# A change to a kernel

A Trainium2 kernel in raw Bass. Each change is traced through the code before it is run; then its result is given, and at the end why.

## The inputs

From the reference program:

~~~python
kernel_name = 'mk_conv_attn_hybrid_d2_conv_nchw128_r2_0a0b21'
~~~

The reference program's inputs, by name, type and shape:

~~~text
x: float32 [8, 64, 32, 32]
L0_conv_w_off1: float32 [18, 64, 3, 3]
L0_conv_b_off1: float32 [18]
L0_conv_w_dc1: float32 [64, 64, 3, 3]
L0_conv_g1: float32 [64]
L0_conv_beta1: float32 [64]
L0_conv_m1: float32 [64]
L0_conv_v1: float32 [64]
L0_conv_w_off2: float32 [18, 64, 3, 3]
L0_conv_b_off2: float32 [18]
L0_conv_w_dc2: float32 [64, 64, 3, 3]
L0_conv_g2: float32 [64]
L0_conv_beta2: float32 [64]
L0_conv_m2: float32 [64]
L0_conv_v2: float32 [64]
L1_attn_Wq: float32 [512, 64]
L1_attn_Wk: float32 [512, 64]
L1_attn_Wv: float32 [512, 64]
L1_attn_Wu: float32 [64, 512]
L1_attn_bu: float32 [64]
L1_ffn_gate_w: float32 [32, 64]
L1_ffn_gate_b: float32 [32]
L1_ffn_weight1: float32 [32, 65, 256]
L1_ffn_weight2: float32 [32, 257, 64]
~~~

## The kernel

This version passes the check below. Parts that the changes do not touch are left out, as marked.

~~~python
import concourse.bass as bass
from concourse import mybir
from contextlib import ExitStack
import numpy as np
F32 = mybir.dt.float32
F16 = mybir.dt.float16
BF16 = mybir.dt.bfloat16
I32 = mybir.dt.int32
U16 = mybir.dt.uint16
ALU = mybir.AluOpType
ACT = mybir.ActivationFunctionType
AX = mybir.AxisListType
NIMG, C, H, W = 8, 64, 32, 32
PAIRS = NIMG // 2
P = 128
PIX = H * W
TAPS = 9
NOFF = 2 * TAPS
PADR, PADC = 1, 1
HP, WP = H + 2 * PADR, W + 2 * PADC
BANK = 512
EPS_BN = 1e-5
REACHES = [2, 2]
NLOAD = 16 * 9
HALVES, HALF_ROWS = 2, H // 2
TILE_ROWS, TILE_COLS = 4, 8
# ... lines 27 to 39 stand in the diff
class Conv:
    pass
def coords(n):
    tile_row, tap = divmod(n, TAPS)
    return [("x", tap, tile_row), ("y", tap, tile_row)]
FIRST_WEIGHTED = [("w", ky, part, 0) for ky in range(3) for part in range(2)][0:5]
FIRST_COORDS = [("x", tap, -1) for tap in range(3)] + coords(0) + coords(1) + [("x", tap, -1) for tap in range(3, 6)]
AHEAD = 2
STEP_WEIGHTED = {0: (2, 1, 0), 4: (0, 0, 1), 5: (0, 1, 1), 6: (1, 0, 1), 7: (1, 1, 1), 8: (2, 0, 1)}
def step_items(tile_row, tap):
    items = coords(TAPS * tile_row + tap + AHEAD)
    if tap in STEP_WEIGHTED:
        ky, part, later = STEP_WEIGHTED[tap]
        items.append(("w", ky, part, tile_row + later))
    return items
BEFORE_LOOP = len(FIRST_WEIGHTED) + len(FIRST_COORDS)
PER_ROW = sum(len(step_items(0, tap)) for tap in range(TAPS))
ITEMS = FIRST_WEIGHTED + FIRST_COORDS + [
    item for tile_row in range(TR) for tap in range(TAPS) for item in step_items(tile_row, tap)]
EMPTIED_AT = {item: k + 1 for k, item in enumerate(ITEMS)}
assert PER_ROW % 2 == 0
def slot_banks(m, k):
    return m.ps[:, FIRST_BANK + 2 * (k % 2):FIRST_BANK + 2 * (k % 2) + 2, :]
def window(cv):
    return TILE_ROWS + 2 * cv.reach, TILE_COLS + 2 * cv.reach, 2 - cv.reach
def near_columns(cv, c, kx):
    _, cols, ahead = window(cv)
    at = TILE_COLS * c + ahead - 2 * kx
    first = max(at, 0)
# ... lines 69 to 139 stand in the diff
                pe.wait_ge(cv.added, i + (ADDED_FROM - 1))
                pe.wait_ge(cv.cleared, 1)
# ... lines 142 to 151 stand in the diff
            pe.wait_ge(cv.s_ready, i * (2 * TAPS) + (2 * t + 2))
            for col in range(TC):
                first, width, skip = near_columns(cv, col, kx)
                for j in range(4):
                    for g in range(2):
                        image = IMAGES[g][j]
                        out = m.ps[C * (image % 2):C * (image % 2) + C, image // 2, 0:OUT_ROWS * W].rearrange(
                            "p (r c) -> p r c", c=W)
                        at = col * window(cv)[1] + skip
                        last = nc.tensor.matmul(out[:, r0:r0 + n, first:first + width],
                                                m.yk[32 * j:32 * j + 32, ky, g, col, kx * C:(kx + 1) * C],
# ... lines 163 to 168 stand in the diff
def x_block(m, cv, tap, tile_row, first=0, n=TILE_ROWS):
    cols = TC * window(cv)[1]
    at = m.hx_near[:, tile_row % 2, tap, 0:TILE_ROWS * 2 * cols]
    return at.rearrange("p (r g n) -> p r g n", g=2, n=cols)[:, first:first + n, :, :]
def y_rows(m, cv, n):
    rows = window(cv)[0]
    return m.hy_near[:, n % HY_SLOTS, GUARD:GUARD + rows * 2 * W].rearrange("p (r g c) -> p r g c", g=2, c=W)
def weighted_act(nc, act, m, cv, k, ky, part):
    act.wait_ge(cv.filled, k + 1)
    nc.scalar.copy(m.yk[:, ky, :, 2 * part:2 * part + 2, :].rearrange("p g a n -> p g (a n)"),
                   slot_banks(m, k)[:, :, 0:384]).then_inc(cv.emptied, 1)
def columns_act(nc, act, m, cv, k, tap, tile_row):
    act.wait_ge(cv.filled, k + 1)
    n = 2 * cv.reach if tile_row < 0 else TILE_ROWS
    block = x_block(m, cv, tap, tile_row, TILE_ROWS - n, n).rearrange("p r g n -> p g r n")
    cols = TC * window(cv)[1]
    nc.scalar.activation(block, slot_banks(m, k)[:, :, 0:n * cols].rearrange("p g (r n) -> p g r n", n=cols), ACT.Abs
                         ).then_inc(cv.emptied, 1)
def rows_act(nc, act, m, cv, k, n):
    act.wait_ge(cv.filled, k + 1)
    if n >= HY_SLOTS:
        act.wait_ge(cv.s_ready, 2 * (n - HY_SLOTS) + 2)
    rows = window(cv)[0]
    nc.scalar.activation(y_rows(m, cv, n).rearrange("p r g c -> p g r c"),
                         slot_banks(m, k)[:, :, 0:rows * W].rearrange("p g (r c) -> p g r c", c=W), ACT.Abs,
                         bias=m.row_bias[:, n // TAPS:n // TAPS + 1]).then_inc(cv.emptied, 1)
# ... lines 195 to 206 left out
def out_rows(m, first, n):
    return m.ps[:, 0:PAIRS, first * W:(first + n) * W]
def sum_rows(m, first, n):
    return m.tokens[:, :, first * W:(first + n) * W]
def sampler_act(nc, act, m, cv):
    k = len(FIRST_WEIGHTED)
    for _ in FIRST_COORDS:
        item_act(nc, act, m, cv, k)
        k += 1
    for tile_row in range(TR):
        for t in range(TAPS):
            if t == 2 and tile_row >= 2:
                cv.rows_act(act, tile_row - 2)
            for kind, *_ in step_items(tile_row, t):
                if t == TAPS - 1 and kind == "w" and tile_row < TR - 1:
# ... lines 222 to 228 left out
def sampler_dve(nc, dve, m, cv):
    rows, cols, ahead = window(cv)
    old = 2 * cv.reach
    hat = (1.0, 1.0, ALU.min, ALU.subtract)
    def hats(n):
        tile_row, tap = divmod(n, TAPS)
        dve.wait_ge(cv.emptied, EMPTIED_AT["x", tap, tile_row])
        x = x_block(m, cv, tap, tile_row)
        nc.vector.tensor_scalar(x, x, *hat).then_inc(cv.hats, 1)
        dve.wait_ge(cv.emptied, EMPTIED_AT["y", tap, tile_row])
        y = y_rows(m, cv, n)
        nc.vector.tensor_scalar(y, y, *hat).then_inc(cv.hats, 1)
    def weights(n):
        tile_row, tap = divmod(n, TAPS)
# ... lines 243 to 245 left out
        for first, count, x in ((0, old, x_block(m, cv, tap, tile_row - 1, TILE_ROWS - old, old)),
                                (old, TILE_ROWS, x_block(m, cv, tap, tile_row))):
            y = m.hy_near[:, n % HY_SLOTS, GUARD + first * 2 * W + ahead - 2 * (tap % 3):]
            y = bass.AP(y.tensor, y.offset, [y.ap[0], [W, 2 * count], [TILE_COLS, TC], [1, cols]])
            dst = s_rows(m, cv, n)[:, first:first + count, :, :]
            nc.vector.tensor_tensor(dst.rearrange("p r g (a c) -> p (r g) a c", a=TC), y,
                                    x.rearrange("p r g (a c) -> p (r g) a c", a=TC), ALU.mult).then_inc(cv.s_ready, 1)
    nc.vector.tensor_copy(m.prime[:, 0:1], m.b_off[:, 0:1]).then_inc(cv.copied, COPIED_FROM)
    nc.vector.tensor_copy(m.prime[:, 1:2], m.b_off[:, 0:1]).then_inc(cv.added, ADDED_FROM)
    def first_hats(taps):
        for tap in taps:
            dve.wait_ge(cv.emptied, EMPTIED_AT["x", tap, -1])
            x = x_block(m, cv, tap, -1, TILE_ROWS - old, old)
# ... lines 259 to 262 left out
    for n in range(TR * TAPS):
        if n + 1 < TR * TAPS:
# ... lines 265 to 273 left out
                                    out_rows(m, 0, 2 * TILE_ROWS), ALU.add).then_inc(cv.added, 1)
            cv.rows_dve(dve, below - 1)
        weights(n)
    dve.wait_ge(cv.sampled, TR * TAPS)
    dve.wait_ge(cv.copied, COPIED_FROM + TR - 1)
    first = TILE_ROWS * (TR - 2)
    for pr in range(PAIRS):
        part = m.tokens[:, pr, first * W:H * W]
# ... lines 282 to 295 stand in the diff
    if count >= RING:
        pe.wait_ge(cv.all_emptied, count - RING + 2)
    for col in (2 * part, 2 * part + 1):
        for j in range(4):
            for g in range(2):
                image = IMAGES[g][j]
                rows = slice(C * (image % 2), C * (image % 2) + C)
                last = nc.tensor.matmul(
                    m.ps[32 * j:32 * j + 32, FIRST_BANK + (count + g) % RING, (col % 2) * 192:(col % 2) * 192 + 192],
                    m.tiled[rows, image // 2, tile_row, col, :], cv.w_dc[rows, 3 * ky:3 * ky + 3, :], start=True, stop=True, skip_group_check=True)
                if col % 2 and j == 3:
                    last.then_inc(cv.all_filled, 1)
def columns_all(nc, pe, m, cv, count, h, tap, col):
    pe.wait_ge(cv.all_emptied, count - RING + 2)
    for g in range(2):
        rows = group_rows(g, 1)
        nc.tensor.matmul(m.ps[:, FIRST_BANK + (count + g) % RING, :],
                         m.sel[rows, (TILE_COLS * col - 2 * (tap % 3) + 4) // 2, :],
                         m.off[rows, tap, HALF_ROWS * W * h:HALF_ROWS * W * (h + 1)],
                         start=True, stop=True, skip_group_check=True).then_inc(cv.all_filled, 1)
def rows_all(nc, pe, m, cv, count, h, tap, tile_row):
    pe.wait_ge(cv.all_emptied, count - RING + 2)
    for g in range(2):
        rows = group_rows(g, 0)
        nc.tensor.matmul(m.ps[:, FIRST_BANK + (count + g) % RING, :],
                         m.sel[rows, (TILE_ROWS * tile_row - 2 * (tap // 3) + 4) // 2, :],
                         m.off[rows, tap, HALF_ROWS * W * h:HALF_ROWS * W * (h + 1)],
                         start=True, stop=True, skip_group_check=True).then_inc(cv.all_filled, 1)
def clear_out(nc, pe, m, cv, h):
    for bank in range(PAIRS):
        if h:
            pe.wait_ge(cv.finished, bank + 1)
        nc.tensor.matmul(m.ps[:, bank, :], m.zeros[:, 0:P], m.zeros[:, :], start=True, stop=True,
                         skip_group_check=True)
def ring_bank(m, count):
    return m.ps[:, FIRST_BANK + count % RING, :]
def all_pe(nc, pe, m, cv):
    count, n = 0, 0
    pe.wait_ge(cv.tiled, TILED)
    pe.wait_ge(cv.emptied, len(FIRST_WEIGHTED))
    for half in range(HALVES):
        pe.wait_ge(cv.moved[half], MOVES)
    for h in range(HALVES):
        clear_out(nc, pe, m, cv, h)
        for tap in range(TAPS):
            ky, kx = divmod(tap, 3)
            if kx == 0:
                for tile_row in range(TR):
                    for part in range(2):
                        weighted_all(nc, pe, m, cv, count, tile_row, part, ky)
                        count += 2
            for col in range(TC):
                columns_all(nc, pe, m, cv, count, h, tap, col)
                count += 2
                for tile_row in range(TR):
# ... lines 351 to 354 left out
                    for j in range(4):
                        for g in range(2):
                            image = IMAGES[g][j]
                            last = nc.tensor.matmul(
                                m.ps[C * (image % 2):C * (image % 2) + C, image // 2, :],
                                m.y[32 * j:32 * j + 32, g, tile_row, col, kx * C:(kx + 1) * C],
                                m.s_all[32 * j:32 * j + 32, n % ALL_SLOTS, g, :],
                                start=False, stop=True, skip_group_check=True)
                    last.then_inc(cv.sampled, 1)
def all_act(nc, act, m, cv):
    count, n = 0, 0
    for h in range(HALVES):
        for tap in range(TAPS):
            if tap % 3 == 0:
                if n:
                    act.wait_ge(cv.sampled, n)
                for tile_row in range(TR):
                    for part in range(2):
                        for g in range(2):
                            act.wait_ge(cv.all_filled, count + 1)
                            dst = m.y[:, g, tile_row, 2 * part:2 * part + 2, :]
                            nc.scalar.copy(dst.rearrange("p a n -> p (a n)"), ring_bank(m, count)[:, 0:384]
                                           ).then_inc(cv.all_emptied, 1)
                            count += 1
            for col in range(TC):
# ... lines 380 to 385 left out
                for tile_row in range(TR):
# ... lines 387 to 398 left out
        for tap in range(TAPS):
# ... lines 400 to 422 left out
def offsets_pe(nc, pe, m, cv):
    if cv.k:
        pe.wait_ge(m.convs[0].done, PAIRS)
        for bank in range(4):
            nc.tensor.matmul(m.ps[:, bank, :], m.zeros[:, 0:P], m.zeros[:, :], start=True, stop=True,
                             skip_group_check=True)
    if cv.k == 0:
        for pr in range(PAIRS):
            pe.wait_ge(m.x_loaded[pr], 16)
    for half in range(HALVES):
        for t in range(TAPS):
            r0 = PADR - 1 + t // 3 + half * HALF_ROWS
            for j in range(4):
                for g in range(2):
                    image = IMAGES[g][j]
                    rows = slice(C * (image % 2), C * (image % 2) + C)
                    src = cv.src[rows, image // 2, :].rearrange("p (r c) -> p r c", c=WP)
# ... lines 440 to 444 left out
    pe.wait_ge(cv.staged, PAIRS)
    for k, (_, ky, part, _) in enumerate(FIRST_WEIGHTED):
        if k >= 2:
            pe.wait_ge(cv.emptied, k - 1)
# ... lines 449 to 476 left out
def tiles_pool(nc, pool, m, cv):
    for h in range(HALVES):
        for pr in range(PAIRS):
            src = cv.src[:, pr, :].rearrange("p (r c) -> p r c", c=WP)
            for col in range(TC):
                part = src[:, PADR + HALF_ROWS * h:PADR + HALF_ROWS * (h + 1),
# ... lines 483 to 486 left out
def offsets_sp(nc, sp, m, cv):
    for half in range(HALVES):
        for g in range(2):
            sp.wait_ge(cv.split, 3 * (2 * half + g + 1))
            for j in range(4):
                sp.dma_start(cv.scratch[half, g, :, j, :, :].rearrange("k t n -> t k n"),
                             m.parts[32 * j:32 * j + NOFF, 2 * half + g, :, :]).then_inc(cv.bounced[half][g], 16)
        for g in range(2):
            sp.wait_ge(cv.bounced[half][g], 64)
            for axis in range(2):
                r = 32 * (2 * g + axis)
                sp.dma_start(m.off[r:r + PARTS, :, half * BANK:(half + 1) * BANK],
                             cv.scratch[half, g, :, :, TAPS * axis:TAPS * (axis + 1), :].rearrange("k j t n -> (k j) t n")
                             ).then_inc(cv.moved[half], 16)
MOVES = 4 * 16
# ... lines 502 to 505 left out
KEYS = TQ + WINDOW
# ... lines 507 to 518 left out
    for pr in range(PAIRS):
# ... lines 520 to 528 left out
    for pr in range(PAIRS):
# ... lines 530 to 546 left out
    for stage in range(PAIRS + 1):
        if stage in beside:
            beside[stage]()
        pr = stage
# ... lines 551 to 556 left out
        pr = stage - 1
# ... lines 558 to 585 left out
    for pr in range(PAIRS):
# ... lines 587 to 592 left out
def norm_pool(nc, pool, m, ln):
    for pr in range(PAIRS):
        pool.wait_ge(ln.rstd_ready, pr + 1)
        x = ln.xt[pr].rearrange("p b (a c) -> p b a c", a=2)
        nc.gpsimd.tensor_tensor(x, x, ln.rstd[:, pr, :].rearrange("p (b a) -> p b a", a=2).unsqueeze(3).to_broadcast(
            [P, PIX // P, 2, C]), ALU.mult).then_inc(ln.scaled, 1)
TURN_AHEAD, SCORES_AHEAD, QUERIES_AHEAD = 1, 2, 3
ALL_BLOCKS = PAIRS * BLOCKS
def attention_pe(nc, pe, m, at):
# ... lines 602 to 604 left out
        first = WINDOW + b % BLOCKS * P
# ... lines 606 to 609 left out
    def scores(i, b):
# ... lines 611 to 614 left out
        for bank in range(2):
            nc.tensor.matmul(m.ps[:, 2 + bank, :], m.identity16[:, :], m.mask[:, :], start=True, stop=False,
                             skip_group_check=True)
        for j in range(TILES):
            for hg in range(HG):
                bank, first = divmod((j * HG + hg) * 2 * KEYS, BANK)
                last = nc.tensor.matmul(m.ps[:, 2 + bank, first:first + 2 * KEYS], at.g[:, b % 2, hg, j, :],
                                        at.pair_windows[:, b % 2, j, :, :], start=False, stop=True,
                                        skip_group_check=True)
# ... lines 624 to 649 left out
    def project_values(i, b):
# ... lines 651 to 653 left out
        for h in range(H4):
            for image in range(2):
                last = nc.tensor.matmul(m.ps[C * image:C * image + C, 7, (b % 2) * P:(b % 2 + 1) * P],
                                        at.b_heads[:, h, :], z[:, image, h, :, :], start=(h == 0), stop=(h == H4 - 1),
                                        skip_group_check=True)
# ... lines 659 to 668 left out
    for image in range(2):
# ... lines 670 to 713 left out
    for image in range(2):
# ... lines 715 to 724 left out
def attention_dve(nc, dve, m, at):
# ... lines 726 to 743 left out
    def keys(i, b):
# ... lines 745 to 747 left out
        for hg in range(HG):
            rows = slice(KEYS * hg, KEYS * hg + KEYS)
# ... lines 750 to 777 left out
        first = at.xh[:, b // BLOCKS, b % BLOCKS * P:b % BLOCKS * P + KEYS]
# ... lines 779 to 799 left out
EXPERTS, TOPK, HID = 32, 8, 256
GROUPS = NIMG * EXPERTS // P
PER_GROUP = NIMG // GROUPS
# ... lines 803 to 808 left out
def experts_pe(nc, pe, m, ex):
# ... lines 810 to 812 left out
        for half in range(2):
# ... lines 814 to 840 left out
        last = nc.tensor.transpose(m.ps[0:C, POOLED_TURNED, g * P:(g + 1) * P], ex.pooled_rows[:, g * C:(g + 1) * C],
                                   m.identity[:, :])
# ... lines 843 to 845 left out
    for e in range(EXPERTS):
        q, k = divmod(e, SIDE)
        last = nc.tensor.matmul(m.ps[ROWS * k:ROWS * (k + 1), HIDDEN_BANKS[q // 2], q % 2 * HID:(q % 2 + 1) * HID],
                                ex.pooled[0:C + 1, e, :], ex.w1[0:C + 1, e, :], start=True, stop=True,
                                skip_group_check=True)
# ... lines 851 to 854 left out
        for part in range(2 * MH):
# ... lines 856 to 862 left out
        for part in range(MH):
# ... lines 864 to 869 left out
        last = nc.tensor.transpose(m.ps[0:C, ANSWER_TURNED[q // 4], q % 4 * P:(q % 4 + 1) * P],
                                   ex.answer_rows[:, q * C:(q + 1) * C], m.identity[:, :])
# ... lines 872 to 874 left out
        last = nc.tensor.transpose(m.ps[:, ANSWERS, g * C:(g + 1) * C], ex.answer[0:C, g * P:(g + 1) * P],
                                   m.identity[0:C, 0:C])
    last.then_inc(ex.answers_in_psum, 1)
    pe.wait_ge(ex.answer_sb, 1)
    for pr in range(PAIRS):
        if pr >= 2:
            pe.wait_ge(ex.joined, 2 * (pr - 1))
        for half in range(2):
            for image in range(2):
                b = 2 * pr + image
                rows = slice(EXPERTS * (b % PER_GROUP), EXPERTS * (b % PER_GROUP + 1))
                last = nc.tensor.matmul(m.ps[C * image:C * image + C, 4 + 2 * (pr % 2) + half, :],
                                        ex.answers[rows, b // PER_GROUP, :],
                                        ex.pick[rows, b // PER_GROUP, half * BANK:(half + 1) * BANK],
                                        start=True, stop=True, skip_group_check=True)
            last.then_inc(ex.spread, 1)
def experts_act(nc, act, m, ex):
    def logits(g):
        act.wait_ge(ex.logits_in_psum, g + 1)
        for half in range(2):
            nc.scalar.activation(ex.pick[:, g, half * BANK:(half + 1) * BANK], m.ps[:, 4 * g + half, :],
# ... lines 896 to 916 left out
def experts_dve(nc, dve, m, ex):
# ... lines 918 to 955 left out
    for pr in range(PAIRS):
        for half in range(2):
            cols = slice(half * BANK, (half + 1) * BANK)
            dve.wait_ge(ex.spread, 2 * pr + half + 1)
            nc.vector.tensor_tensor(m.tokens[:, pr, cols], m.tokens[:, pr, cols],
                                    m.ps[:, 4 + 2 * (pr % 2) + half, :], ALU.add).then_inc(ex.joined, 1)
class Memory:
    pass
def program(nc, a, out):
    ctx = ExitStack()
    with ctx:
        def sb(name, shape, dt=F32):
            return ctx.enter_context(nc.sbuf_tensor(name, shape, dt))
        def sem(name):
            return ctx.enter_context(nc.semaphore(name))
        m = Memory()
        m.ps = ctx.enter_context(nc.psum_tensor("banks", [P, 8, BANK], F32))
        m.sel = sb("sel", [P, VERSIONS, P], F16)
        m.near_sel = sb("near_sel", [P, NEAR_VERSIONS, P], F16)
        m.identity = sb("identity", [P, P])
        m.tiled = sb("tiled", [P, PAIRS, TR, TC, TILE_ROWS * TILE_COLS])
        m.zeros = sb("zeros", [P, BANK], F16)
        hy_buffer = sb("hy", [P, 2 * 2 * (PIX + 2 * GUARD)])
        m.hy = hy_buffer[:, :].rearrange("p (s g n) -> p s g n", s=2, g=2)
        hy_room = BANK + 2 * GUARD
        m.hy_near = hy_buffer[:, 4 * BANK:4 * BANK + HY_SLOTS * hy_room].rearrange("p (s n) -> p s n", s=HY_SLOTS)
        y_buffer = sb("y", [P, 2 * TR * TC * 192 + 3072])
        m.y = y_buffer[:, 0:2 * TR * TC * 192].rearrange("p (g s c n) -> p g s c n", g=2, s=TR, c=TC)
# ... lines 984 to 990 stand in the diff
        m.tokens = sb("tokens", [P, PAIRS, PIX])
        bn = sb("bn", [P, 2, 4])
        bn_inv = sb("bn_inv", [P, 2])
        bn_shift = sb("bn_shift", [P, 2])
        bn_tmp = sb("bn_tmp", [P, 4])
        m.abs_max = sb("abs_max", [P, PAIRS + 1])
        m.off32 = hy_buffer[:, 0:4 * BANK].rearrange("p (b n) -> p b n", b=4)
        m.parts = m.tokens[:, 0:3, :].rearrange("p a n -> p (a n)").bitcast(BF16).rearrange(
            "p (b k n) -> p b k n", b=4, k=3)
        far = sb("far", [1, 6])
        far_flag = sb("far_flag", [1, 2], I32)
        m.b_off = sb("b_off", [P, 2])
        m.row_bias = sb("row_bias", [P, TR + 1])
        m.prime = sb("prime", [P, 2])
        eps_bn = sb("eps_bn", [P, 1])
        loaded = sem("loaded")
        prepared = sem("prepared")
        bn_sqrt = sem("bn_sqrt")
        bn_steps = sem("bn_steps")
# ... lines 1010 to 1018 stand in the diff
        for k in range(2):
            cv = Conv()
            cv.k = k
            cv.reach = REACHES[k]
            cv.w_dc_loaded = [(m.conv1_loaded, CONV1_LOADS), (loaded, NLOAD)][k]
            spare = k * ((PAIRS + 1) * (WINDOW + PIX) - PAIRS * HP * WP)
            place = sb(f"src{k}", [P, PAIRS * HP * WP + spare])
            places.append(place)
            cv.src = place[:, 0:PAIRS * HP * WP].rearrange("p (i n) -> p i n", i=PAIRS)
            cv.w_off = sb(f"w_off{k}", [P, TAPS, NOFF])
            cv.w_dc = sb(f"w_dc{k}", [P, TAPS, C])
            cv.off_in_psum = sem(f"c{k}_off_in_psum")
            cv.max_ready = sem(f"c{k}_max_ready")
            cv.max_turned = sem(f"c{k}_max_turned")
            cv.max_steps = sem(f"c{k}_max_steps")
            cv.flag_ready = sem(f"c{k}_flag_ready")
            cv.off_ready = sem(f"c{k}_off_ready")
            cv.split = sem(f"c{k}_split")
            cv.bounced = [[sem(f"c{k}_bounced{h}{g}") for g in range(2)] for h in range(HALVES)]
            cv.moved = [sem(f"c{k}_moved{h}") for h in range(HALVES)]
# ... lines 1039 to 1044 stand in the diff
            cv.all_filled = sem(f"c{k}_all_filled")
            cv.all_emptied = sem(f"c{k}_all_emptied")
            cv.copied = sem(f"c{k}_copied")
            cv.added = sem(f"c{k}_added")
            cv.done = sem(f"c{k}_done")
            cv.hats = sem(f"c{k}_hats")
            cv.s_ready = sem(f"c{k}_s_ready")
            cv.sampled = sem(f"c{k}_sampled")
            cv.finished = sem(f"c{k}_finished")
            convs.append(cv)
        def finish0_act(act, h, strips_done):
            act.wait_ge(convs[0].sampled, strips_done)
            for pr in range(PAIRS):
                dst = convs[1].src[:, pr, :].rearrange("p (r c) -> p r c", c=WP)
                nc.scalar.activation(dst[:, PADR + HALF_ROWS * h:PADR + HALF_ROWS * (h + 1), PADC:PADC + W],
                                     m.ps[:, pr, :].rearrange("p (r c) -> p r c", c=W), ACT.Relu,
# ... lines 1061 to 1064 left out
        def finish1_dve(dve, h, strips_done):
            dve.wait_ge(convs[1].sampled, strips_done)
            for pr in range(PAIRS):
                src = convs[0].src[:, pr, :].rearrange("p (r c) -> p r c", c=WP)
                nc.vector.scalar_tensor_tensor(
                    m.tokens[:, pr, BANK * h:BANK * (h + 1)].rearrange("p (r c) -> p r c", c=W),
                    m.ps[:, pr, :].rearrange("p (r c) -> p r c", c=W), bn_inv[:, 1:2],
                    src[:, PADR + HALF_ROWS * h:PADR + HALF_ROWS * (h + 1), PADC:PADC + W],
# ... lines 1073 to 1079 left out
        def image_rows(buffer, first, n):
            rows = buffer[:, :, :].rearrange("p i (r c) -> p i r c", c=WP)
            return rows[:, :, PADR + first:PADR + first + n, PADC:PADC + W]
        def summed(first, n):
            return m.tokens[:, :, first * W:(first + n) * W].rearrange("p i (r c) -> p i r c", c=W)
        def rows0_act(act, tile_row):
            act.wait_ge(convs[0].added, ADDED_FROM + tile_row + 1)
            first = TILE_ROWS * tile_row
            nc.scalar.activation(image_rows(convs[1].src, first, TILE_ROWS), summed(first, TILE_ROWS), ACT.Relu,
                                 bias=bn_shift[:, 0:1], scale=bn_inv[:, 0:1])
        def last0_act(act):
            first = TILE_ROWS * (TR - 2)
            for pr in range(PAIRS):
                act.wait_ge(convs[0].added, ADDED_FROM + TR - 2 + pr + 1)
                nc.scalar.activation(image_rows(convs[1].src, first, 2 * TILE_ROWS)[:, pr, :, :],
                                     summed(first, 2 * TILE_ROWS)[:, pr, :, :], ACT.Relu,
                                     bias=bn_shift[:, 0:1], scale=bn_inv[:, 0:1]).then_inc(convs[0].done, 1)
        def rows1_dve(dve, tile_row):
            dve.wait_ge(convs[1].added, ADDED_FROM + tile_row + 1)
            first = TILE_ROWS * tile_row
            for pr in range(PAIRS):
                part = summed(first, TILE_ROWS)[:, pr, :, :]
                nc.vector.scalar_tensor_tensor(part, part, bn_inv[:, 1:2],
                                               image_rows(convs[0].src, first, TILE_ROWS)[:, pr, :, :],
# ... lines 1104 to 1108 left out
        def last1_dve(dve):
            first = TILE_ROWS * (TR - 2)
            for pr in range(PAIRS):
                dve.wait_ge(convs[1].added, ADDED_FROM + TR - 2 + pr + 1)
                part = summed(first, 2 * TILE_ROWS)[:, pr, :, :]
                nc.vector.scalar_tensor_tensor(part, part, bn_inv[:, 1:2],
                                               image_rows(convs[0].src, first, 2 * TILE_ROWS)[:, pr, :, :],
                                               ALU.mult, ALU.add).then_inc(convs[1].done, 1)
        def last1_act(act):
            first = TILE_ROWS * (TR - 2)
# ... lines 1119 to 1128 left out
        at = Attention()
# ... lines 1130 to 1133 left out
        src0, src1 = places
        at.xh = src1[:, :].rearrange("p (i n) -> p i n", i=PAIRS + 1)
        at.windows = src0[:, 0:2048].rearrange("p (s j n) -> p s j n", s=4, j=TILES)
        at.pair_windows = src0[:, 2048:3072].rearrange("p (s j a k) -> p s j a k", s=2, j=TILES, a=2)
        at.g = hx_all[:, 0:2048].rearrange("p (s g j n) -> p s g j n", s=2, g=HG, j=TILES)
        at.p = hx_all[:, 2048:4096].rearrange("p (s a n) -> p s a n", s=2, a=2)
        at.pt = hx_all[:, 4096:5120].rearrange("p (a n) -> p a n", a=2)
        at.xw = hat_all[:, 0:2048].rearrange("p (s a j n) -> p s a j n", s=2, a=2, j=TILES)
        at.z = hat_all[:, 2048:3072].rearrange("p (a n) -> p a n", a=2)
        at.a_heads = s_all[:, 0:1024].rearrange("p (h n) -> p h n", h=HEADS)
        at.b_heads = y_all[:, 8192:8448].rearrange("p (h n) -> p h n", h=H4)
        at.stats = sb("stats", [P, 2, 3, 2, TILES * HG])
        at.mark = sb("mark", [P, 3])
        at.ln, ex = LayerNorm(), Experts()
        ex.ln = LayerNorm()
        at.ln.xh = [at.xh[:, pr, WINDOW:WINDOW + PIX] for pr in range(PAIRS)]
        at.ln.xt = [hx_all[:, 2048 + pr * PIX:2048 + (pr + 1) * PIX].rearrange("p (b n) -> p b n", n=P)
                    for pr in range(PAIRS)]
        ex.ln.xh = [src0[:, pr * PIX:(pr + 1) * PIX] for pr in range(PAIRS)]
        ex.xt = src1[:, 0:4096].rearrange("p (c r n) -> p c r n", c=CHUNKS, r=PAIRS)
        ex.ln.xt = [ex.xt[:, :, pr, :] for pr in range(PAIRS)]
        norm_stats = sb("norm_stats", [P, 3, PAIRS, STATS])
# ... lines 1156 to 1172 left out
        at.g_in_psum = sem("at_g_in_psum")
        at.g_ready = sem("at_g_ready")
        at.xw_in_psum = sem("at_xw_in_psum")
        at.xw_ready = sem("at_xw_ready")
        at.scores_in_psum = sem("at_scores_in_psum")
        at.shifted = sem("at_shifted")
        at.probs_ready = sem("at_probs_ready")
        at.pt_in_psum = sem("at_pt_in_psum")
        at.pt_ready = sem("at_pt_ready")
        at.z_in_psum = sem("at_z_in_psum")
        at.z_ready = sem("at_z_ready")
        at.projected = sem("at_projected")
        at.added = sem("at_added")
        at.windows_ready = sem("at_windows_ready")
        at.pair_windows_ready = sem("at_pair_windows_ready")
        at.exp_ready = sem("at_exp_ready")
        at.max_ready = sem("at_max_ready")
        at.sum_ready = sem("at_sum_ready")
        at.rsum_ready = sem("at_rsum_ready")
        w_attn = y_all[0:C, 0:4 * HEADS * C].rearrange("p (k n) -> p k n", k=4)
        m.identity16 = sb("identity16", [P, P], F16)
        m.mask = sb("mask", [P, BANK], F16)
        m.eps_ln = sb("eps_ln", [P, 1])
        m.bu = sb("bu", [P, 1])
        m.image_of = sb("image_of", [P, 2])
        m.w_gate = sb("w_gate", [P, 2 * EXPERTS])
        m.b_gate = sb("b_gate", [P, 1])
        ex.w1 = y_all[:, 0:8192].rearrange("p (e n) -> p e n", e=EXPERTS)
        ex.w2 = [off_buffer[:, :].bitcast(F32)[:, k * EXPERTS * C:(k + 1) * EXPERTS * C].rearrange(
# ... lines 1202 to 1213 left out
        ex.top = sb("top", [P, GROUPS, 2, TOPK])
        ex.neg_max = sb("neg_max", [P, GROUPS])
        ex.gate_sum = sb("gate_sum", [P, GROUPS])
        ex.gate_rsum = sb("gate_rsum", [P, GROUPS])
# ... lines 1218 to 1242 left out
        ex.hidden_turned = sem("ex_hidden_turned")
        ex.answer_copied = sem("ex_answer_copied")
        ex.answers_in_psum = sem("ex_answers_in_psum")
        heads_loaded = sem("heads_loaded")
        heads_cleared = sem("heads_cleared")
        heads_in_psum, heads_ready, cleared = sem("heads_in_psum"), sem("heads_ready"), sem("cleared")
        out_done = sem("out_done")
        block = ctx.enter_context(nc.Block())
# ... lines 1251 to 1257 stand in the diff
                 (m.image_of[:, :], a["image_of"]),
                 (m.w_gate[:, :], a["w_gate"]), (m.b_gate[:, :], a["b_gate"])]
        assert NLOAD == 16 * len(loads)
        @block.sync
        def _(sp):
            sp.dma_start(convs[0].w_off[:, :, :], a["w_off1"]).then_inc(w_off_loaded, 16)
            sp.dma_start(m.b_off[:, :], a["b_off"]).then_inc(w_off_loaded, 16)
            sp.dma_start(m.row_bias[:, :], a["row_bias"]).then_inc(w_off_loaded, 16)
            sp.dma_start(bn[:, :, :], a["bn"]).then_inc(w_off_loaded, 16)
            for i in range(2):
                sp.dma_start(convs[0].src[:, i, :], a["x"][:, i, :]).then_inc(m.x_loaded[i], 16)
            for i in range(2, PAIRS):
                sp.dma_start(convs[0].src[:, i, :], a["x"][:, i, :]).then_inc(m.x_loaded[i], 16)
            sp.wait_ge(off_cleared, 1)
            for dst, src in conv1_loads:
                sp.dma_start(dst, src).then_inc(m.conv1_loaded, 16)
            for dst, src in loads:
                sp.dma_start(dst, src).then_inc(loaded, 16)
# ... lines 1276 to 1290 left out
        def _(pool):
# ... lines 1292 to 1295 left out
            nc.gpsimd.memset(places[1][:, :], 0.0).then_inc(prepared, 1)
            for cv in convs:
# ... lines 1298 to 1303 left out
                stage_pool(nc, m, cv, 0)
# ... lines 1305 to 1324 left out
        def _(act):
# ... lines 1326 to 1340 left out
            def head_products():
                act.wait_ge(heads_cleared, 1)
                act.wait_ge(heads_in_psum, 2)
                for image in range(2):
                    rows = slice(C * image, C * image + C)
                    nc.scalar.activation(at.a_heads[rows, :, rows],
                                         m.ps[rows, 6, :].rearrange("p (h n) -> p h n", h=HEADS),
# ... lines 1348 to 1354 left out
        def _(dve):
            nc.vector.memset(off_buffer[:, :], 0.0).then_inc(off_cleared, 1)
# ... lines 1357 to 1365 left out
            for cv in convs:
# ... lines 1367 to 1371 left out
                nc.vector.tensor_scalar(far_flag[0:1, cv.k:cv.k + 1], far[0:1, cv.k:cv.k + 1], cv.reach, None,
# ... lines 1373 to 1388 left out
        def _(pe):
            pe.wait_ge(prepared, 2)
            for bank in range(8):
                nc.tensor.matmul(m.ps[:, bank, :], m.zeros[:, 0:P], m.zeros[:, :], start=True, stop=True,
                                 skip_group_check=True)
            pe.wait_ge(w_off_loaded, 64)
            for cv in convs:
# ... lines 1396 to 1400 left out
                pe.wait_ge(cv.moved[0], MOVES)
# ... lines 1402 to 1407 left out
            def head_products():
# ... lines 1409 to 1415 left out
                for h in range(HEADS):
                    hg, h4 = divmod(h, H4)
# ... lines 1418 to 1427 left out
def constants():
    f32, f16 = np.float32, np.float16
    c = {}
    sel = np.zeros((4, ROWS_OFF, VERSIONS, P), f16)
    pixel = np.arange(P) % 32
    for axis in range(2):
        at = [pixel // TILE_COLS, pixel % TILE_COLS][axis]
        for version in range(VERSIONS):
            for row in range(PARTS):
                sel[axis::2, row, version] = np.arange(P) // 32 == row % 4
# ... lines 1438 to 1453 stand in the diff
    places[:, ROW_ONE - PARTS] = 1
    places[0::2, 0] = np.arange(H)[:, None]
    places[1::2, 0] = np.arange(W)[None, :]
    for ahead in range(2):
        for kx in range(3):
            places[1::2, ROW_MOD - PARTS + ahead * 3 + kx] = ((np.arange(W) + 2 * kx - ahead) % TILE_COLS)[None, :]
    c["places"] = (places.reshape(4, ROWS_OFF - PARTS, TAPS * PIX).view(np.uint32) >> 16).astype(np.uint16)
    c["row_bias"] = np.tile(-TILE_ROWS * np.arange(TR + 1, dtype=f32), (P, 1))
# ... lines 1462 to 1467 left out
def layout(v):
# ... lines 1469 to 1471 left out
    for k in (1, 2):
# ... lines 1473 to 1475 left out
        d[f"w_dc{k}"] = np.concatenate([w, w])
# ... lines 1477 to 1483 left out
    per_head.append(v["L1_attn_Wu"].T.reshape(HEADS, C, C).transpose(1, 0, 2))
# ... lines 1485 to 1497 left out
def kernel(**inputs):
# ... lines 1499 to 1509 left out
    out = nc.dram_tensor("out_dram", (PAIRS, P, PIX), F32, kind="ExternalOutput").ap()
    program(nc, aps, out)
    r = _run(nc, [arrays], core_ids=[0])
    return r.results[0]["out_dram"].reshape(NIMG, C, H, W)
~~~

## The check

Each version is built for the chip and then run in the instruction-level simulator with its race detector on. The run must end, and the outputs must be finite and agree with the reference within bounds. A version can fail by a data race, a semaphore race, a deadlock, NaN or inf, wrong values, a read of memory that it has not written, or a refusal by the build. The simulator fills memory that was never written with NaN and refuses most reads of bytes that still belong to an earlier tile.

## Change 1, to the kernel above

~~~diff
--- before.py
+++ after.py
@@ -27,13 +27,14 @@
 TR, TC = H // TILE_ROWS, W // TILE_COLS
 GUARD = 4
 SLOTS, HY_SLOTS = 3, 3
-IMAGES = [[0, 1, 2, 3], [5, 4, 7, 6]]
+IMAGES = [[0, 2, 1, 3], [5, 7, 4, 6]]
 PARTS = 12
 ROW_COORD, ROW_MOD, ROW_ONE, ROWS_OFF = 12, 13, 19, 20
-OFF_TAIL = 160
+OFF_HEAD, OFF_TAIL = 16, 160
+MARGIN = 4
 FIRST_BANK = 4
 OUT_ROWS = 12
-VERSIONS, NEAR_VERSIONS = 17, 30
+VERSIONS, NEAR_VERSIONS = 17, 15
 COPIED_FROM, ADDED_FROM = 1, 2
 def group_rows(g, axis):
     return slice(32 * (2 * g + axis), 32 * (2 * g + axis) + ROWS_OFF)
@@ -69,71 +70,61 @@
     return first, min(at + cols, W) - first, first - at
 def weighted_near(nc, m, cv, k, ky, part):
     for col in (2 * part, 2 * part + 1):
-        for j in range(4):
+        for half in range(2):
             for g in range(2):
-                image = IMAGES[g][j]
+                image = IMAGES[g][2 * half]
                 rows = slice(C * (image % 2), C * (image % 2) + C)
                 last = nc.tensor.matmul(
-                    m.ps[32 * j:32 * j + 32, FIRST_BANK + 2 * (k % 2) + g, (col % 2) * 192:(col % 2) * 192 + 192],
-                    m.stage[rows, image // 2, col, :], cv.w_dc[rows, 3 * ky:3 * ky + 3, :],
-                    start=True, stop=True, skip_group_check=True)
+                    m.ps[C * half:C * half + C, FIRST_BANK + 2 * (k % 2) + g, (col % 2) * 192:(col % 2) * 192 + 192],
+                    m.stage[rows, col, 2 * g:2 * g + 2, :].rearrange("p a n -> p (a n)"),
+                    cv.w_dc[rows, 3 * ky:3 * ky + 3, :], start=True, stop=True, skip_group_check=True)
     last.then_inc(cv.filled, 1)
-def columns_near(nc, m, cv, k, tap, row, n, i=None):
-    _, cols, ahead = window(cv)
+def columns_near(nc, m, cv, k, tap, row, n):
+    rows, cols, ahead = window(cv)
     kx = tap % 3
     for late in range(2):
         wide = 2 * cv.reach if late else TILE_COLS
-        first = tap * PIX + row * W + ahead - 2 * kx + TILE_COLS * late
+        first = MARGIN + row * W + ahead - 2 * kx + TILE_COLS * late
         for g in range(2):
-            src = m.off_flat[:, first:first + n * W] if i is None else tile_rows(m.off_flat, first, n, i)
-            src = src.rearrange("p (r c w) -> p r c w", c=TC, w=TILE_COLS) if i is None else src.rearrange(
-                "p r (c w) -> p r c w", c=TC)
+            part = group_rows(g, 1)
+            src = m.near_off[part, tap, first:first + n * W].rearrange("p (r c w) -> p r c w", c=TC, w=TILE_COLS)
             dst = slot_banks(m, k)[:, g, 0:n * TC * cols].rearrange("p (r c w) -> p r c w", c=TC, w=cols)
             last = nc.tensor.matmul(dst[:, :, :, TILE_COLS * late:TILE_COLS * late + wide],
-                                    m.near_sel[:, 6 + ((ahead * 3 + kx) * 2 + late) * 2 + g, :], src[:, :, :, 0:wide],
+                                    m.near_sel[part, 3 + (ahead * 3 + kx) * 2 + late, :], src[:, :, :, 0:wide],
                                     start=True, stop=True, skip_group_check=True)
     last.then_inc(cv.filled, 1)
-def tile_rows(off_flat, first, n, i):
-    room = (TAPS * PIX + OFF_TAIL - first) // W * W
-    return off_flat[:, first:first + room].rearrange("p (r c) -> p r c", c=W)[:, bass.ds(i * TILE_ROWS, n), :]
-def rows_near(nc, m, cv, k, tap, row, i=None):
+def rows_near(nc, m, cv, k, tap):
     n = window(cv)[0]
-    first = tap * PIX + row * W
     for g in range(2):
-        src = m.off_flat[:, first:first + n * W] if i is None else tile_rows(m.off_flat, first, n, i)
-        dst = slot_banks(m, k)[:, g, 0:n * W]
-        last = nc.tensor.matmul(dst if i is None else dst.rearrange("p (r c) -> p r c", c=W),
-                                m.near_sel[:, tap // 3 * 2 + g, :], src, start=True, stop=True, skip_group_check=True)
+        part = group_rows(g, 0)
+        last = nc.tensor.matmul(slot_banks(m, k)[:, g, 0:n * W], m.near_sel[part, tap // 3, :],
+                                m.near_off[part, tap, MARGIN:MARGIN + n * W], start=True, stop=True,
+                                skip_group_check=True)
     last.then_inc(cv.filled, 1)
 def first_row(cv, tap):
     return window(cv)[2] - 2 * (tap // 3)
-def new_rows(cv, tap):
-    return first_row(cv, tap) + 2 * cv.reach
 def s_rows(m, cv, n):
     rows, cols, _ = window(cv)
     return m.s[:, n % SLOTS, 0:rows * 2 * TC * cols].rearrange("p (r g n) -> p r g n", g=2, n=TC * cols)
 def sampler_pe(nc, pe, m, cv):
     old = 2 * cv.reach
-    for half in range(HALVES):
-        pe.wait_ge(cv.moved[half], MOVES)
     for k, item in enumerate(FIRST_COORDS, len(FIRST_WEIGHTED)):
         kind, tap, tile_row = item
         pe.wait_ge(cv.emptied, k - 1)
+        pe.wait_ge(cv.off_near, tap + 1)
         if kind == "y":
-            rows_near(nc, m, cv, k, tap, first_row(cv, tap))
+            rows_near(nc, m, cv, k, tap)
         elif tile_row < 0:
-            columns_near(nc, m, cv, k, tap, first_row(cv, tap), old)
+            columns_near(nc, m, cv, k, tap, 0, old)
         else:
-            columns_near(nc, m, cv, k, tap, new_rows(cv, tap), TILE_ROWS)
+            columns_near(nc, m, cv, k, tap, old, TILE_ROWS)
     with pe.Fori(0, TR) as i:
         k = BEFORE_LOOP
         for t in range(TAPS):
-            later, tap = divmod(t + AHEAD, TAPS)
+            tap = (t + AHEAD) % TAPS
             pe.wait_ge(cv.emptied, i * PER_ROW + (k - 1))
-            columns_near(nc, m, cv, k, tap, new_rows(cv, tap) + TILE_ROWS * later, TILE_ROWS, i)
-            k += 1
-            pe.wait_ge(cv.emptied, i * PER_ROW + (k - 1))
-            rows_near(nc, m, cv, k, tap, first_row(cv, tap) + TILE_ROWS * later, i)
+            pe.wait_ge(cv.off_near, i * TAPS + (t + AHEAD + 1))
+            columns_near(nc, m, cv, k, tap, old, TILE_ROWS)
             k += 1
             if t == 0:
                 pe.wait_ge(cv.copied, i + COPIED_FROM)
@@ -142,10 +133,6 @@
                 for bank in range(PAIRS):
                     nc.tensor.matmul(m.ps[:, bank, 0:OUT_ROWS * W], m.zeros[:, 0:P], m.zeros[:, 0:OUT_ROWS * W],
                                      start=True, stop=True, skip_group_check=True)
-            if t in STEP_WEIGHTED:
-                pe.wait_ge(cv.emptied, i * PER_ROW + (k - 1))
-                if STEP_WEIGHTED[t] == (0, 0, 1):
-                    pe.wait_ge(cv.staged, i * PAIRS + 2 * PAIRS)
             ky, kx = divmod(t, 3)
             n = window(cv)[0]
             r0 = TILE_ROWS + first_row(cv, t)
@@ -163,6 +150,13 @@
                                                 s_rows(m, cv, t)[32 * j:32 * j + 32, :, g, at:at + width],
                                                 start=False, stop=True, skip_group_check=True)
             last.then_inc(cv.sampled, 1)
+            pe.wait_ge(cv.emptied, i * PER_ROW + (k - 1))
+            if t in STEP_WEIGHTED:
+                pe.wait_ge(cv.emptied, i * PER_ROW + k)
+                if STEP_WEIGHTED[t] == (0, 0, 1):
+                    pe.wait_ge(cv.staged, i * PAIRS + 2 * PAIRS)
+            rows_near(nc, m, cv, k, tap)
+            k += 1
             if t in STEP_WEIGHTED:
                 weighted_near(nc, m, cv, k, *STEP_WEIGHTED[t][0:2])
                 k += 1
@@ -282,14 +276,24 @@
         nc.vector.tensor_tensor(part, part, m.ps[:, pr, 0:2 * TILE_ROWS * W], ALU.add).then_inc(cv.added, 1)
     cv.last_dve(dve)
 def sampler_pool(nc, pool, m, cv):
-    for tile_row in range(1, TR + 1):
-        pool.wait_ge(cv.filled, EMPTIED_AT["w", 2, 1, tile_row - 1])
-        stage_pool(nc, m, cv, min(tile_row, TR - 1))
+    rows = window(cv)[0]
+    for half in range(HALVES):
+        pool.wait_ge(cv.moved[half], MOVES)
+    for n in range(TR * TAPS + AHEAD):
+        tile_row, tap = divmod(n, TAPS)
+        if tile_row:
+            pool.wait_ge(cv.filled, EMPTIED_AT["y", tap, tile_row - 1])
+        at = OFF_HEAD + tap * PIX + (TILE_ROWS * tile_row + first_row(cv, tap)) * W - MARGIN
+        size = rows * W + 2 * MARGIN
+        nc.gpsimd.tensor_copy(m.near_off[:, tap, 0:size], m.off_flat[:, at:at + size]).then_inc(cv.off_near, 1)
+        if tap == AHEAD - 1 and tile_row:
+            pool.wait_ge(cv.filled, EMPTIED_AT["w", 2, 1, tile_row - 1])
+            stage_pool(nc, m, cv, min(tile_row, TR - 1))
 def stage_pool(nc, m, cv, tile_row):
     for pr in range(PAIRS):
         src = cv.src[:, pr, :].rearrange("p (r c) -> p r c", c=WP)
         rows = src[:, PADR + TILE_ROWS * tile_row:PADR + TILE_ROWS * (tile_row + 1), PADC:PADC + W]
-        nc.gpsimd.tensor_copy(m.stage[:, pr, :, :].rearrange("p a (r c) -> p a r c", c=TILE_COLS),
+        nc.gpsimd.tensor_copy(m.stage[:, :, pr, :].rearrange("p a (r c) -> p a r c", c=TILE_COLS),
                               rows.rearrange("p r (a c) -> p a r c", c=TILE_COLS)).then_inc(cv.staged, 1)
 ALL_SLOTS, RING = 2, 4
 def weighted_all(nc, pe, m, cv, count, tile_row, part, ky):
@@ -984,7 +988,8 @@
         m.hx = y_buffer[:, 12288:12288 + 2 * BANK].rearrange("p (s g n) -> p s g n", s=1, g=2)
         m.yk = y_buffer[:, 0:4608].rearrange("p (k g c n) -> p k g c n", k=3, g=2, c=TC)
         m.hx_near = y_buffer[:, 4608:4608 + 2 * TAPS * 384].rearrange("p (s t n) -> p s t n", s=2, t=TAPS)
-        m.stage = sb("stage", [P, PAIRS, TC, TILE_ROWS * TILE_COLS])
+        m.stage = sb("stage", [P, TC, PAIRS, TILE_ROWS * TILE_COLS])
+        m.near_off = sb("near_off", [P, TAPS, 3 * MARGIN + 8 * W], BF16)
         s_buffer = sb("s", [P, 3072])
         m.s = s_buffer[:, 0:SLOTS * 768].rearrange("p (s n) -> p s n", s=SLOTS)
         m.s_all = s_buffer[:, 0:ALL_SLOTS * 2 * BANK].rearrange("p (s g n) -> p s g n", s=ALL_SLOTS, g=2)
@@ -1010,9 +1015,9 @@
         bn_ready = sem("bn_ready")
         off_cleared = sem("off_cleared")
         convs, places = [], []
-        off_buffer = sb("off", [P, TAPS * PIX + OFF_TAIL], BF16)
+        off_buffer = sb("off", [P, OFF_HEAD + TAPS * PIX + OFF_TAIL], BF16)
         m.off_flat = off_buffer[:, :]
-        m.off = off_buffer[:, 0:TAPS * PIX].rearrange("p (t n) -> p t n", t=TAPS)
+        m.off = off_buffer[:, OFF_HEAD:OFF_HEAD + TAPS * PIX].rearrange("p (t n) -> p t n", t=TAPS)
         m.convs = convs
         m.x_loaded = [sem(f"x_loaded{i}") for i in range(PAIRS)]
         m.conv1_loaded, w_off_loaded = sem("conv1_loaded"), sem("w_off_loaded")
@@ -1039,6 +1044,7 @@
             cv.scratch = nc.dram_tensor(f"offsets{k}_dram", (HALVES, 2, 3, 4, NOFF, BANK), BF16, kind="Internal").ap()
             cv.tiled = sem(f"c{k}_tiled")
             cv.staged = sem(f"c{k}_staged")
+            cv.off_near = sem(f"c{k}_off_near")
             cv.cleared = sem(f"c{k}_cleared")
             cv.filled = sem(f"c{k}_filled")
             cv.emptied = sem(f"c{k}_emptied")
@@ -1251,7 +1257,7 @@
         conv1_loads = [(convs[0].w_dc[:, :, :], a["w_dc1"]), (m.near_sel[:, :, :], a["near_sel"])]
         for rg in range(4):
             conv1_loads.append((m.sel[32 * rg:32 * rg + ROWS_OFF, :, :], a["sel"][rg]))
-            conv1_loads.append((off_buffer.bitcast(U16)[32 * rg + ROW_COORD:32 * rg + ROW_ONE + 1, 0:TAPS * PIX], a["places"][rg]))
+            conv1_loads.append((off_buffer.bitcast(U16)[32 * rg + ROW_COORD:32 * rg + ROW_ONE + 1, OFF_HEAD:OFF_HEAD + TAPS * PIX], a["places"][rg]))
         loads = [(m.identity[:, :], a["identity"]),
                  (convs[1].w_off[:, :, :], a["w_off2"]), (convs[1].w_dc[:, :, :], a["w_dc2"]),
                  (m.identity16[:, :], a["identity16"]), (m.mask[:, :], a["mask"]), (m.bu[:, :], a["bu"]),
@@ -1438,16 +1444,15 @@
             sel[axis::2, ROW_COORD, version] = 1
             sel[axis::2, ROW_ONE, version] = -2 - (2 * version - 4) - at
     near = np.zeros((4, 32, NEAR_VERSIONS, P), f16)
-    for g in range(2):
-        for ky in range(3):
-            near[2 * g, 0:ROWS_OFF, ky * 2 + g] = sel[2 * g, :, 2 - ky]
-        for ahead in range(2):
-            for kx in range(3):
-                for late in range(2):
-                    version = near[2 * g + 1, :, 6 + ((ahead * 3 + kx) * 2 + late) * 2 + g]
-                    version[0:PARTS] = sel[2 * g + 1, 0:PARTS, 0]
-                    version[ROW_MOD + ahead * 3 + kx] = 1
-                    version[ROW_ONE] = ahead - 2 + TILE_COLS * late - pixel % TILE_COLS
+    for ky in range(3):
+        near[0::2, 0:ROWS_OFF, ky] = sel[0::2, :, 2 - ky]
+    for ahead in range(2):
+        for kx in range(3):
+            for late in range(2):
+                version = near[1::2, :, 3 + (ahead * 3 + kx) * 2 + late]
+                version[:, 0:PARTS] = sel[1::2, 0:PARTS, 0]
+                version[:, ROW_MOD + ahead * 3 + kx] = 1
+                version[:, ROW_ONE] = ahead - 2 + TILE_COLS * late - pixel % TILE_COLS
     c["near_sel"] = near.reshape(P, NEAR_VERSIONS, P)
     c["sel"] = sel
     places = np.zeros((4, ROWS_OFF - PARTS, TAPS, H, W), f32)
~~~

### Trace

1. Hunks in order.
 - Constants: IMAGES reordered; OFF_HEAD=16, MARGIN=4; NEAR_VERSIONS 30 to 15.
 - weighted_near: 64-row matmuls over two pairs; stage layout [P, TC, PAIRS, 32].
 - columns_near/rows_near: read m.near_off and a 20-partition slice of near_sel instead of off_flat over 128 partitions.
 - sampler_pe: waits on moved dropped, off_near waits added; rows_near moved after the sampling matmuls; the emptied waits move.
 - sampler_pool: copies of off_flat windows into near_off, incrementing off_near; staging moved inside.
 - Memory: stage, near_off, off_buffer plus 16 elements, semaphore off_near; places load shifted; near constants.

2. IMAGES. For g=0 the list is [0,2,1,3], for g=1 [5,7,4,6]. In weighted_near, half=0 takes image 0 (rows 0:64) and g=0 pairs 0:2; the stationary is 64 rows by 2*32=64 columns, giving partitions 0..31 pair 0 (image 0) and 32..63 pair 1 (image 2). This agrees with j=0,1. half=1 takes image 1, rows 64:128, pairs 0,1: images 1,3. For g=1, half 0 has image IMAGES[1][0]=5, rows 64:128, pairs 2,3: images 5,7. Half 1 has image 4: 4,6. All agree.
 - The rearrange "p a n -> p (a n)" on stage[rows, col, 2g:2g+2, :] is contiguous. Row tiles differ: half 0 g=0 uses row 0, column 0, bank A; half 1 g=0 uses row 64, column 64, bank A. Different row tiles write different quadrants of one bank. The passing code had images 0..3 with alternating row tiles at 32-partition outputs, also in separate quadrants. The PSUM page reports the collision for one bank × quadrant; these quadrants are disjoint.

3. Do other users of IMAGES follow? The sampling matmul uses C*(image%2) and image//2 with j, generic. weighted_all uses image; all_pe uses image; offsets_pe uses image for its src rows. Its outputs and the split to parts go by j, and the coordinates in off are indexed by (k j), so partition blocks and offset rows stay consistent. Sampling for j=0 and j=1 at g=0 now goes to the same output partitions 0:64 in banks 0 and 1, from row tiles 0 and 32. Could different row tiles write one bank × quadrant? Earlier, j=0,g=0 image 0 had bank 0 and partitions 0:64; j=1 image 1 bank 0 and 64:128. Now every (j,g) image still has its own bank and half. Each value of `col` has only one matmul per image, so consecutive matmuls hit distinct bank × quadrant: (0 low),(5: bank 2 high),(2: bank 1 low),(7: bank 3 high),(1: bank 0 high),(4: bank 2 low),(3),(6). The next col returns to image 0 with row tile 0, the same row tile. No conflict in that set.

4. off_near producer. near_off copies are [128, size], dtype BF16, from m.off_flat BF16, on GpSimd, SBUF to SBUF: legal. Size is rows*W+8, and window for reach 2 gives rows 8, cols 12, ahead 0, so 256+8=264. near_off's last dim is 3*4+8*32=268. Positions 264..267 are not written. columns_near reads first = MARGIN + row*W + ahead - 2*kx + 8*late, through first+n*W.
 - row=old=4, n=4, kx=0, late=1: first = 4+128+0+8 = 140, end 268. The slice is within 268. Elements read: src[:,:,:,0:wide] with wide=4 for late. The last row starts 140+96=236; c=3 gives 260, elements 260..263. These lie within 264. So the unwritten tail is sliced but not read.
 - late=0, kx=0: first 132, last c: 132+96+24=252..259. Fine. kx=2, late=0: first=128, low end fine. tile_row<0: row 0, kx=2: first=0; n=4. Fine. kx=0 late=1 row 0: 12..; fine.
 - rows_near: MARGIN to 4+256=260. Fine.

5. Source bounds. at = 16 + tap*1024 + (4*tile_row + first_row)*32 - 4, first_row = 0 - 2*(tap//3), so 0,-2,-4. tap=0: 12. tap 6, tile_row 0: 16+6144-128-4=6028, fine. Can at be negative? tap 0..2 has first_row 0, so the minimum is 12. Maximum: n ranges to TR*TAPS+AHEAD = 74, so n=73 gives tile_row 8, tap 1: at = 12+1024+1024=2060. tile_row 7 tap 8: 12+8192+(28-4)*32=8972, end 9236; buffer is 16+9216+160=9392. tile_row 7, tap 2: inside. All are in bounds. off_buffer is wholly memset by DVE at `nc.vector.memset(off_buffer[:, :], 0.0)`, so head and tail are written.
 - Values at the image border: rows above the image read the previous tap's rows, as the old flat index did (tap*PIX + row*W). The old code read the same bytes, now shifted by OFF_HEAD. For kx=2, tap 2, first = 2048+0-4: same. For tap 0 the old first was 0 at least.
 - What of 8-wide groups crossing a row? Old source index = tap*PIX+row*W+ahead-2kx+8late; new = at + MARGIN + (row_new)*W + the same; with at+MARGIN=16+tap*PIX+(4*tile_row+first_row)*W. The old new_rows = first_row+2*reach = first_row+4, matching row=old=4. Identical.

6. Dynamic i: `tile_rows` removed, near_off holds the window of the current tile_row. In the loop, step t uses tap=(t+2)%9, n=9i+t+2, and waits off_near >= i*9+t+3 = n+1. Copy number n (0-based) increments to n+1. Agrees. The last is i=7, t=8: 63+11=74 = total copies. Agrees.
 - Pre-loop: FIRST_COORDS items order x(0..2,-1), coords(0), coords(1), x(3..5,-1); wait tap+1. Item taps 6..8 at -1: reach 2 with first_row -4: FIRST_COORDS includes no x for taps 6-8 at -1, as before. The waits ask at most 6, and pool makes copies 0..8 with no wait on filled. Fine.
 - But the window for tap 0 must persist until x(0,0), y(0,0) and x(0,-1) are consumed; next written at n=9 (tile_row 1), waiting filled >= EMPTIED_AT["y",0,0].

7. WAR on near_off. Copy n with tile_row>=1 waits filled >= EMPTIED_AT["y", tap, tile_row-1]. EMPTIED_AT[item]=k+1 with k the index in ITEMS; each item increments filled once at its last matmul. y is the later of x and y in coords order: x(tap), y(tap). For taps 3..5, x(tap,-1) is issued pre-loop, before. PE matmuls complete in program order per the TensorE page, so filled at y covers x and earlier. But x(3..5,-1) at index after coords(0), coords(1) precede coords(2). Fine.
 - Does rows_near in the new place keep the ITEMS order? Step order in ITEMS: x, y, then w. PE order: columns_near (k), sampling, rows_near (k+1), weighted (k+2). Same order. filled counts increase in item order.
 - The g matmuls in each item: only the last increments, and both precede. In rows_near g=0 reads partitions 0..19, g=1 reads 64..83: different row tiles, different banks (slot banks g). Are matmuls in different row groups concurrent yet completing in order? The TensorE page says MATMULs are pc-monotone in start and end. columns_near: parts 32..51 and 96..115; late 0 and 1 to the same bank from the same row tile; g to separate banks.

8. Bank collisions of different row tiles. Slot bank 4+2(k%2)+g: an x item for g=0 writes from row tile 32; the next item in the same slot, two later, may be y (row 0) or w, ordered by the emptied wait. Within an item, bank g is written only from one row tile per quadrant. K=20 rows at partition 96: a start of 96 with 20 rows is legal at 32-row tile positions, and all_pe uses `m.sel[rows,...]` with group_rows likewise. near_sel is BF16/F16? sel F16 with off BF16 already mix in columns_all and in the old near form.

9. Emptied waits. At t: the first wait, emptied >= i*PER_ROW + k-1, guards slot k%2 (item k-2 emptied, count k-1). Then after columns, k+1; the wait `i * PER_ROW + (k - 1)` now guards item k=y. For weighted, the item number is y+1 = k+1, needing emptied >= k; the new code waits `i * PER_ROW + k` before rows_near. Item index k_w = k+1 needs k_w - 1 = k. Correct value. Is it a deadlock to require emptied >= k before rows_near is issued? emptied=k means items 0..k-1 emptied, where k-1 is the x item just filled. That is already filled. Act empties x of tap: no wait on y. columns_act waits filled only. So no cycle there.
 - Act at t==2 runs cv.rows_act, which for conv 0 waits on added; and for w at t = 8 an extra branch in omitted lines 222 to 228. Probably a wait on sampled before overwriting m.yk. The PE samples before rows_near, so sampled t has been incremented.

10. Does moving rows_near after the sampling create a cycle? Sampling at t in row i waits s_ready >= 18i+2t+2, that is weights(n=9i+t). DVE, before weights(n), does hats(n+1) when n+1<72, needing emptied of y(n+1). y(n+1) is produced in step n-1 (AHEAD=2: step t makes n+2), already issued after sampling n-1. At step n PE waits s_ready for n, DVE needs hats(n+1) = y of step n-1, issued before step n. No cycle. At n=0: hats(0), hats(1) from the pre-loop. coords(1) is in FIRST_COORDS. Fine.
 - rows_act for n waits s_ready >= 2(n-3)+2, satisfied by weights(n-3): act handles y(n+2) needing weights(n-1), before. Fine.
 - Act ordering: x(-1) items in act pre-loop as before. x_block slot tile_row%2 reuse has no new hazard: x(tap,tile_row+1) writes the slot of tile_row-1, read by weights(tap,tile_row), n=9i+tap. x(n+9) is emptied in step n+7; PE reaches it after sampling n+6, so weights(n) is done transitively.
 - x item in step t is now filled before sampling as before.
 - hats on m.hx_near wait on emptied x only, unchanged.

11. Pool order and staging. After copy n with tap==1 and tile_row>=1, pool waits filled >= EMPTIED_AT["w",2,1,tile_row-1], then stages row tile_row. STEP_WEIGHTED: t=0 gives (2,1,0), so w(2,1,r) is in step 0 of row r; FIRST_WEIGHTED has five, lacking (2,1). For tile_row=1: copy n=9 waits y(0,0) (pre-loop), n=10 waits y(1,0); then filled of w(2,1,0), in row 0 step 0. Before that PE needs off_near up to 3 at i=0,t=0: copies 0..8 done. No cycle. Staging before copy n=11, which waits y(2,0), row 0 step 0 before w. Fine.
 - PE at row 0 step 4 waits staged >= 0+8: initial 4 plus row 1's 4. Pool has done it after step 0. PE step 7 needs off_near >= 10; fine. For tile_row=8: n=73, tap 1, stage min(8,7) after w(2,1,7), giving 4+32=36 = i=7: 28+8. Agrees. n=72 waits y(0,7), filled in row 6 step 7. n=73 waits y(1,7), row 6 step 8. Fine.
 - stage overwritten only after w(2,1) filled, the last read of that row. Next-row weights at t=4.. wait staged. t=4 is (0,0,1), which precedes 5..8. Fine.

12. Does the last row's extra y items leave anything undone? i=7: taps t=7,8 read copies 72, 73, covered. Copy n for tile_row 8 reads at most tap 1. Good.
 - Second conv: near_off copy 0 of conv 1 (tile_row 0) has no filled wait on conv 1, but overwrites near_off read by conv 0's last matmuls. It waits moved[half] of conv 1, which follows conv 1 offsets, after `pe.wait_ge(m.convs[0].done, PAIRS)`, after conv 0's sampling. Ordered transitively through PE, split, SP DMA. 

13. WAR on off. Conv 1's DMA into m.off must follow the pool copies of conv 0; previously PE reads. The chain: PE's loop waits off_near 74, conv 0's done, conv 1's offsets, split, SP. All copies precede. In the far branch (all_pe) PE waits moved itself.
 - Removal of moved waits from sampler_pe: line 1401, `pe.wait_ge(cv.moved[0], MOVES)`, stays for the branch. Pool reads off after moved 0 and 1 and needs the places load (rows 12..18), conv1_loaded. PE's use of near_sel needs conv1_loaded too, through w_dc_loaded waits on PE in unprinted lines. Does pool wait for conv1_loaded? Before copies 0 to 8 the lines printed in sampler_pool wait only for moved. The moved DMAs are on SP: sp waits `off_cleared`, issues conv1_loads, then offsets. Issue order is not completion order. SP's lines 1276 to 1290 and Pool's 1298 to 1324 are left out, and Pool's waits before stage_pool or the branch are there.

14. Can the pool's read of places rows be ordered otherwise? moved follows split, which follows DVE/ACT work on offsets from PE, which for conv 0 waits w_off_loaded and x_loaded; cv.emptied for FIRST_WEIGHTED needs w_dc, hence a conv1_loaded wait by PE before the weighted products in offsets_pe after staged. The split of offsets does not need those. The far flag's path, though, is after the offsets: pool must learn the branch value, through flag_ready. PE's `pe.wait_ge(cv.moved[0], MOVES)` is before the branch too.
 - So from printed lines only, the chain conv1_loaded -> Pool is not shown: conv1_loads is a set of 10 DMAs; a wait by PE on w_dc_loaded orders PE, and in sampler_pool only filled carries that wait to Pool. Copies 0..8 have no filled wait. In the passing code the readers of off_flat were all PE, so its single wait sufficed. The new reader is Pool. all-branch tiles_pool reads only src, so Pool needed no such wait before, unless the diff adds one: no hunk touches Pool's block at 1290 to 1324.

15. Does a passing-code Pool line close this by chance? Pool's stage_pool(0) reads src; Pool's branch wait is on flag_ready. flag_ready comes from DVE after far, which rests on max_turned (PE transpose of abs_max, using identity, that is in `loads`, a later list on semaphore loaded, or on PE waiting for it). For conv 0 the transpose uses m.identity, so PE must wait loaded 144 or the like before it. SP issue order puts `loads` after conv1_loads. PE's program order: offsets_pe includes the weighted products with w_dc (conv1_loaded waited) at its printed end, `for k, (_, ky, part, _) in enumerate(FIRST_WEIGHTED)`, before lines 449 to 476, where the max transposes plausibly sit. If the transposes follow, max_turned follows PE's conv1_loaded wait, and flag_ready carries it to Pool, since Pool must branch on the flag before sampler_pool.

16. Space: near_off is 9*268*2=4824 bytes, near_sel falls by 15*128*2=3840, off grows 32; net 1016 bytes per partition, plus two semaphores. The total cannot be formed. off_buffer.bitcast(F32) slices for ex.w2: size 9392 bf16 = 4696 words, even; fine. near_sel rows 20..31 of groups are zero and unread.
 - places load shape: 7 rows by 9216, matching c["places"].
 - near constants: near[0::2,0:20,ky] = sel[0::2,:,2-ky], shapes (2,20,128) each. version near[1::2,:,idx] is a view through basic slicing, (2,32,128); version[:, ROW_MOD+..]=1 and the ROW_ONE vector broadcast. Row index 3+((1*3+2)*2+1)=14 <15.

17. Weighing. All counts, windows and orders close. The riskiest access is Pool's first read of the loaded places rows, which this trace leaves to the flag chain through `FIRST_WEIGHTED` on PE; next is near_off reuse, closed by `pool.wait_ge(cv.filled, EMPTIED_AT["y", tap, tile_row - 1])`. The forecast is a pass, with a race on the places rows as the remaining danger.

Verdict before the run: it passes the check (chance of passing: 72 in 100).

### Result

The version passed the check.

## Why change 1 passed

A near version deadlocked:

~~~text
DeadlockException: Deadlock detected!
simulate(): machine quiescent with 43 timeline(s) still parked — deadlock:
  core 0 I-113: parked on SemWait { wait: SyncWait { sync_type: semaphore, id: 146, ant_name: Some("c1_split"), wait_mode: sem_ge_imm, wait_value: Some(3), wait_reg: None }, receive_overhead_ns: 0 }
  core 0 I-196: parked on SemWait { wait: SyncWait { sync_type: semaphore, id: 129, ant_name: Some("c0_filled"), wait_mode: sem_ge_imm, wait_value: Some(18), wait_reg: None }, receive_overhead_ns: 35 }
[cut]
~~~

From that version to this one:

~~~diff
--- before.py
+++ after.py
@@ -287,7 +287,7 @@
         size = rows * W + 2 * MARGIN
         nc.gpsimd.tensor_copy(m.near_off[:, tap, 0:size], m.off_flat[:, at:at + size]).then_inc(cv.off_near, 1)
-        if tap == 3:
-            pool.wait_ge(cv.filled, EMPTIED_AT["w", 2, 1, tile_row])
-            stage_pool(nc, m, cv, min(tile_row + 1, TR - 1))
+        if tap == AHEAD - 1 and tile_row:
+            pool.wait_ge(cv.filled, EMPTIED_AT["w", 2, 1, tile_row - 1])
+            stage_pool(nc, m, cv, min(tile_row, TR - 1))
 def stage_pool(nc, m, cv, tile_row):
     for pr in range(PAIRS):
~~~

The place most easily broken is Pool's queue in `sampler_pool`, which both copies offset windows and stages image rows. PE needs copies before it can fill any coordinate item, so a Pool wait on `cv.filled` may stand only after every copy that the awaited fill needs.

`EMPTIED_AT["w", 2, 1, 0]` is 18: 5 first weighted items, 10 first coordinates, then x, y and w of step 0. Before the loop PE works through `FIRST_COORDS` under `pe.wait_ge(cv.off_near, tap + 1)`, up to 6 for x of tap 5.

The near version waited under `if tap == 3:` after copy n=3, so `off_near` stopped at 4 while PE needed 5 for x of tap 4. Item 17 was never filled. The message shows the `c0_filled` wait at 18, matching that line. The parked `c1_split` wait is likely only downstream.

Here `if tap == AHEAD - 1 and tile_row:` first waits after copy n=10, at `off_near` 11. In general PE needs 9r+3 copies for w(2,1,r), or 6 at r=0 because of the prologue, and Pool has made 9(r+1)+2. Copies 9(r+1) and 9(r+1)+1 wait only on y items issued before that w. The staging still comes before PE's `staged` wait at step 4. The rule, that a wait must not stand ahead of work its own signal needs, comes from the code's counts.

The trace in hindsight. Steps 6 and 11 decided it: the pre-loop waits need at most 6 copies, copies 0 to 8 have no `filled` wait, and Pool's first staging wait comes after copy 10. That is the ordering the near version lost. Recounted, steps 13 and 16 miscount the places load: the slice from `ROW_COORD` to `ROW_ONE+1` is 8 rows, 12 to 19, not 7 rows or 12 to 18. `c["places"]` has 8 rows too, so the shapes still match and the forecast is not affected. The other counts of copies and waits hold. Steps 13 to 15 rest on left-out lines: the order of the places load before Pool's first read, and where PE's flag work sits, are guessed. The race detector's pass settles that for the simulator only; on a chip it is not run. Step 17 named that read as the riskiest, while the near version broke at the staging wait.

To carry over. When one in-order queue both supplies a consumer and waits for its progress, count for the first trip, prologue included, how many supplies the consumer needs to reach the awaited signal, and check that they all precede the wait.
